# A change to a kernel

A Trainium2 kernel in raw Bass. Each change is traced through the code before it is run; then its result is given, and at the end why.

## The inputs

From the reference program:

~~~python
kernel_name = 'mk_xattn_ffn_d2_seqx_r4_1a9d7b'
~~~

The reference program's inputs, by name, type and shape:

~~~text
x: float32 [4, 512, 512]
ctx_1024: float32 [4, 512, 256]
L0_xattn_in_proj_w: float32 [512, 256]
L0_xattn_conv_w: float32 [512, 4]
L0_xattn_conv_b: float32 [512]
L0_xattn_x_proj_w: float32 [48, 512]
L0_xattn_dt_proj_w: float32 [512, 16]
L0_xattn_dt_proj_b: float32 [512]
L0_xattn_A_log: float32 [512, 16]
L0_xattn_D: float32 [512]
L0_ffn_gate_weight: float32 [64, 512]
L0_ffn_gate_up_proj: float32 [64, 384, 512]
L0_ffn_down_proj: float32 [64, 512, 192]
L0_ffn_similarity: float32 [64, 64]
L1_xattn_Wq: float32 [512, 2048]
L1_xattn_Wk: float32 [256, 2048]
L1_xattn_Wv: float32 [256, 2048]
L1_xattn_Wo: float32 [2048, 512]
L1_xattn_gq: float32 [128]
L1_xattn_gk: float32 [128]
L1_ffn_w1: float32 [2048, 512]
L1_ffn_w2: float32 [512, 2048]
~~~

## The kernel

This version passes the check below. Parts that the changes do not touch are left out, as marked.

~~~python
import concourse.bass as bass
from concourse import mybir
from contextlib import ExitStack
FP32 = mybir.dt.float32
F32R = mybir.dt.float32r
BF16 = mybir.dt.bfloat16
I32 = mybir.dt.int32
U32 = mybir.dt.uint32
ALU = mybir.AluOpType
ACT = mybir.ActivationFunctionType
AX = mybir.AxisListType
P = 128
BATCH, SEQ, DM = 4, 512, 512
ST = SEQ // P
# ... lines 15 to 17 left out
KC = CD // P
DI = 512
EC = DI // P
# ... lines 21 to 24 left out
NG = DS // G
# ... lines 26 to 31 left out
FILLS, FILL, FILL_Y = BATCH * NG // 2 - 1, 14, 5
# ... lines 33 to 35 left out
KVS = BATCH * (SEQ // P) * (NH * HD // DM)
# ... lines 37 to 45 left out
def wait(eng, sem, value):
    if not isinstance(value, int) or value > 0:
        eng.wait_ge(sem, value)
# ... lines 49 to 64 left out
    def sb(self, name, shape, dt=FP32):
        return self.ctx.enter_context(self.nc.sbuf_tensor(name, shape, dt))
    def ps(self, name, shape, dt=FP32):
        return self.ctx.enter_context(self.nc.psum_tensor(name, shape, dt))
    def sem(self, name):
        return self.nc.alloc_semaphore(name)
def make_constants(nc, c):
    const_made = c.const_made
    with nc.Block() as block:
        @block.gpsimd
        def _(pool):
            pool.memset(c.ident[:, :], 0.0).then_inc(const_made, 1)
            pool.memset(c.power[:, :], -0.5)
            pool.wait_ge(const_made, 1)
            pool.affine_select(out=c.ident[:, :], in_=c.ident[:, :], compare_op=ALU.not_equal, fill=1.0,
                               base=0, pattern=[[-1, P]], channel_multiplier=1).then_inc(const_made, 1)
def norm_statistics(nc, c, tag, loads=(), first=0):
    with ExitStack() as ctx:
# ... lines 83 to 93 left out
        def _(dve):
            with dve.Fori(first, NT) as t:
                dve.bn_stats(bn6[:, ds1(t), :].rearrange("p a b -> p (a b)"),
                             c.X[:, ds1(t), :].rearrange("p a b -> p (a b)")).then_inc(stats_made, 1)
# ... lines 98 to 112 left out
def state_space(nc, c, m, d):
    with ExitStack() as ctx:
        p = Pipe(nc, ctx)
        block = ctx.enter_context(nc.Block())
        STEPS = EC * NG
        PAIR = 2 * NG
        GROUPS = BATCH * STEPS // 2
        BR = 3
        w_in = p.sb("w_in", [P, KC, DI])
        w_x = p.sb("w_x", [P, EC, DR + 2 * DS])
        w_dt = p.sb("w_dt", [DR, DI])
# ... lines 124 to 130 stand in the diff
        x_pad = p.sb("x_pad", [P, EC, SEQ + TAPS - 1])
        dbc = p.sb("dbc", [DR + 2 * DS, SEQ])
        pos, mag, den = p.sb("pos", [P, EC, SEQ]), p.sb("mag", [P, EC, SEQ]), p.sb("den", [P, EC, SEQ])
        u, delta, du = p.sb("u", [P, 2, EC, SEQ]), p.sb("delta", [P, 2, EC, SEQ]), p.sb("du", [P, 2, EC, SEQ])
# ... lines 135 to 138 left out
        gate, gated = p.sb("gate", [P, EC, SEQ]), p.sb("gated", [P, 2, SEQ])
        decay = [p.ps(f"ps_decay{i}", [P, G * SEQ]) for i in range(2)]
        ps_y = [p.ps(f"ps_y{i}", [P, SEQ]) for i in range(2)]
        bank = [p.ps(f"ps_a{i}", [P, SEQ]) for i in range(2)]
        first_bank = [bank[0], bank[1], ps_y[0], ps_y[1]]
        x_loaded, small_loaded, filled = p.sem("x_loaded"), p.sem("small_loaded"), p.sem("filled")
        ctx_loaded = [p.sem("ctx_loaded0"), p.sem("ctx_loaded1")]
        x_made, x_copied, diag_made = p.sem("x_made"), p.sem("x_copied"), p.sem("diag_made")
        conv_done, u_made = p.sem("conv_done"), p.sem("u_made")
# ... lines 148 to 154 stand in the diff
        bc_loaded = [p.sem(f"bc_loaded{i}") for i in range(BR)]
        ready = p.sem("ssm_ready")
        decay_made, input_made = p.sem("decay_made"), p.sem("input_made")
        scanned, product_made, product_used = p.sem("scanned"), p.sem("product_made"), p.sem("product_used")
        gate_made, y_summed, y_gated = p.sem("gate_made"), p.sem("y_summed"), p.sem("y_gated")
        y_turned, x_added = p.sem("y_turned"), p.sem("x_added")
        def block_of(q):
            b, s = q // STEPS, q % STEPS
            return b, s, b * EC + s // PAIR * 2 + s % 2
        def group_of(q):
            b, s = q // STEPS, q % STEPS
            return b * (STEPS // 2) + s // 2
        def slot(x, n):
            return x[:, n // EC % 2, n % EC, :]
        def log_part(ec):
            return x_pad[:, ec, TAPS - 1:]
        @block.sync
        def _(sp):
# ... lines 173 to 179 left out
            def load_bc(g):
                b, ng = g // (STEPS // 2), g % NG
# ... lines 182 to 184 left out
                        .rearrange("a n l -> a (n l)").broadcast_to([P, G * SEQ])
                    sp.dma_start(bc[:, g % BR, n, :, :].rearrange("p g l -> p (g l)"), src).then_inc(bc_loaded[g % BR], 16)
            def fill(dram, first, last):
# ... lines 188 to 198 stand in the diff
                sp.dma_start(d_skip[:, :], col(d["d_skip"])).then_inc(small_loaded, 16)
            sp.dma_start(a_log[:, :].rearrange("p (c n) -> p c n", n=DS),
                         d["a_log"].rearrange("(c p) n -> p c n", p=P)).then_inc(small_loaded, 16)
            sp.dma_start(c.X[:, :, :], d["x"].rearrange("(t p) n -> p t n", p=P)).then_inc(x_loaded, 16)
# ... lines 203 to 206 left out
            for g in range(GROUPS):
                b, r = g // (STEPS // 2), g % (STEPS // 2)
# ... lines 209 to 211 left out
                if r == 4 and b + 2 < BATCH:
                    sp.wait_ge(x_made, (b + 1) * EC)
                    load_ctx(b + 2)
                if r == 12 and b + 1 < BATCH:
                    store_bc(b + 1)
                for dram, skip, n in ((m.rows_dram, 0, FILLS * FILL), (m.y_dram, MINT, FILLS * FILL_Y)):
                    first, last = g * n // GROUPS, (g + 1) * n // GROUPS
                    if last > first:
                        fill(dram, skip + first, skip + last)
# ... lines 221 to 223 left out
        def _(pe):
            def project(b, ec, out):
                pe.wait_ge(ctx_loaded[b % 2], b // 2 * 16 + 16)
                for k in range(KC):
                    mm = pe.matmul(out[:, :], w_in[:, k, ec * P:(ec + 1) * P], ctx_t[:, b % 2, k, :],
# ... lines 229 to 235 left out
            def project_u(b, out):
                pe.wait_ge(u_made, b * EC + EC)
                for ec in range(EC):
                    mm = pe.matmul(out[0:DR + 2 * DS, :], w_x[:, ec, :], u[:, b % 2, ec, :], start=ec == 0, stop=ec == EC - 1)
                mm.then_inc(dbc_made, 1)
            def project_dt(b, ec, out):
# ... lines 242 to 257 stand in the diff
                    turn(n - 1, bank[1])
                if s == 16:
                    pe.wait_ge(*((u_made, nn + 3) if more else (x_added, n)))
                    turn(n, bank[1])
                if s == 18:
                    pe.wait_ge(x_added, n + 1)
                    turn(n + 1, bank[1])
# ... lines 265 to 277 stand in the diff
                    project(nb, 3, bank[0])
                if s == 6:
                    pe.wait_ge(x_copied, nn + 3)
                    convolve(0, bank[1])
                if s == 7:
                    pe.wait_ge(x_copied, nn + 4)
                    convolve(1, bank[0])
                if s == 11:
                    pe.wait_ge(u_made, nn + 1)
                    convolve(2, bank[1])
                if s == 12:
                    pe.wait_ge(u_made, nn + 2)
                    convolve(3, bank[0])
                if s == 17:
                    project_u(nb, bank[0])
                if s == 19:
                    project_dt(nb, 0, bank[0])
                if s == 20:
                    pe.wait_ge(x_added, n + 2)
                    project_dt(nb, 1, bank[1])
                if s == 23:
                    pe.wait_ge(pos_made, nn + 1)
                    project_dt(nb, 2, bank[0])
# ... lines 301 to 322 stand in the diff
                pe.wait_ge(product_made, q + 1)
                for g in range(G):
                    mm = pe.matmul(ps_y[e][:, :], c.ident[:, :], c_state[:, q % 2, g, :], start=False, stop=False)
                mm.then_inc(product_used, 1)
                if r >= PAIR - 2:
                    pe.matmul(ps_y[e][:, 0:2], c.ident[:, :], zero2[:, :], start=False, stop=True).then_inc(y_summed, 1)
                also(b, s)
            last = BATCH * EC
            pe.wait_ge(x_added, last - 2)
            turn(last - 2, bank[1])
            turn(last - 1, bank[0])
        @block.scalar
# ... lines 335 to 341 stand in the diff
                act.wait_ge(dbc_stored, b * 16)
                act.wait_ge(v_made, b * EC)
                act.activation(dbc[:, :], out[0:DR + 2 * DS, :], ACT.Copy).then_inc(dbc_copied, 1)
            def keep_u(b, ec, out):
                act.wait_ge(conv_done, b * EC + ec + 1)
                wait(act, y_summed, (b - 1) * EC)
                act.activation(u[:, b % 2, ec, :], out[:, :], ACT.Silu, bias=conv_b[:, ec:ec + 1]).then_inc(u_made, 1)
# ... lines 349 to 357 stand in the diff
                for ec in ecs:
                    act.wait_ge(mag_made, b * EC + ec + 1)
                    act.activation(mag[:, ec, :], mag[:, ec, :], ACT.Exp, scale=-1.0).then_inc(exp_made, 1)
            def logarithms(b, ecs):
                for ec in ecs:
# ... lines 363 to 368 stand in the diff
                    act.wait_ge(normed, 1)
                    wait(act, y_gated, t - EC + 1)
                    act.activation(gate[:, ec, :], c.X[:, t, :], ACT.Silu, scale=c.rstd[:, t:t + 1],
                                   bias=c.nbias[:, t:t + 1]).then_inc(gate_made, 1)
            def decays(q):
                b, s, n = block_of(q)
                act.wait_ge(delta_made, n + 1)
                wait(act, scanned, q - 1)
                for g in range(G):
                    i = n % EC * DS + s % PAIR // 2 * G + g
                    e = act.activation(decay[q % 2][:, g * SEQ + 1:(g + 1) * SEQ], slot(delta, n)[:, 1:], ACT.Exp,
                                       scale=a_neg[:, i:i + 1])
# ... lines 381 to 389 stand in the diff
                if s in (5, 7, 8, 9):
                    ec = (5, 7, 8, 9).index(s)
                    keep_x(nb, ec, bank[ec // 2 % 2 if ec < 3 else 0])
                if s == 21:
                    keep_dbc(nb, bank[0])
                if s == 11:
                    keep_u(nb, 0, bank[1])
                    keep_u(nb, 1, bank[0])
                if s == 16:
                    keep_u(nb, 2, bank[1])
                    keep_u(nb, 3, bank[0])
                if s == 23:
                    parts(nb, 0, bank[0])
                if s == 24:
                    parts(nb, 1, bank[1])
                if s == 25:
                    exponents(nb, (0, 1))
                if s == 26:
                    logarithms(nb, (0, 1))
                if s == 27:
                    parts(nb, 2, bank[0])
                if s == 28:
                    parts(nb, 3, bank[1])
                if s == 29:
# ... lines 414 to 420 stand in the diff
                keep_u(0, ec, first_bank[ec])
            for ec in range(EC):
# ... lines 423 to 431 stand in the diff
                if value > 0:
                    pool_waits(pool, c, sem, value)
# ... lines 434 to 452 stand in the diff
                waits(bc_loaded[g % BR], g // BR * 32 + 32)
                waits(du_made, n + 1)
                waits(scanned, q - 1)
                waits(product_made, q - 2)
                after_sums((q - 3) // STEPS, (q - 3) % STEPS)
                pool.tensor_tensor(out=b_u[:, q % 2, :, :],
                                   in0=slot(du, n).rearrange("p (a l) -> p a l", a=1).broadcast_to([P, G, SEQ]),
                                   in1=bc[:, g % BR, 0, :, :], op=ALU.mult).then_inc(input_made, 1)
            waits(n_eps, 1)
            pool.tensor_tensor(out=c.rstd[:, :], in0=vare[:, :], in1=c.power[:, 0:NT], op=ALU.pow).then_inc(n_rooted, 1)
            for q in range(BATCH * STEPS):
                input_product(q)
        @block.vector
        def _(dve):
            def keep_x_first(ec, out):
                dve.wait_ge(x_made, ec + 1)
                dve.tensor_copy(x_pad[:, ec, TAPS - 1:], out[:, :]).then_inc(x_copied, 1)
# ... lines 470 to 509 stand in the diff
                wait(dve, product_made, q - 1)
                dve.tensor_tensor_scan(state[:, q % 2, :], decay[q % 2][:, :],
                                       b_u[:, q % 2, :, :].rearrange("p g l -> p (g l)"),
# ... lines 513 to 521 left out
            def apply_gate(n):
                dve.wait_ge(y_summed, n + 1)
                dve.wait_ge(gate_made, n + 1)
# ... lines 525 to 587 stand in the diff
                keep_x_first(ec, first_bank[ec])
            dve.wait_ge(x_loaded, 16)
            for t in range(NT):
                dve.bn_stats(bn6[:, t, :], c.X[:, t, :]).then_inc(n_stats, 1)
# ... lines 592 to 595 left out
            dve.wait_ge(n_aggregated, 1)
            dve.tensor_scalar(out=vare[:, :], in0=bn2[:, :, 1], scalar1=EPS, scalar2=None, op0=ALU.add).then_inc(n_eps, 1)
            keep_dbc_first(bank[0])
# ... lines 599 to 620 stand in the diff
        block = ctx.enter_context(nc.Block())
        w_gate = p.sb("w_gate", [P, KD, NE])
        xn_t = p.sb("xn_t", [P, 2, KD, P])
# ... lines 624 to 631 left out
        pieces += [(m.raw_ctx[:, b, :], [flat(m.ctx_t[:, b, h, :, :]) for h in range(2)], m.ctx_here)
                   for b in range(BATCH)]
        @block.gpsimd
        def _(pool):
            for i, (src, out, here) in enumerate(pieces):
                pool_waits(pool, c, kv_high, i + 1)
                pool.tensor_tensor(out=out[1], in0=src, in1=out[0], op=ALU.subtract)
# ... lines 639 to 643 left out
        def _(dve):
            with dve.Fori(0, NT) as t:
                row = lambda x: x[:, ds1(t), :].rearrange("p a l -> p (a l)")
                dve.tensor_scalar(out=row(m.xn), in0=row(c.X), scalar1=c.rstd[:, ds1(t)],
                                  scalar2=c.nbias[:, ds1(t)], op0=ALU.mult, op1=ALU.add).then_inc(normed, 1)
        @block.tensor
        def _(pe):
            pe.wait_ge(gate_loaded, 16)
            for t in range(NT + 1):
                if t < NT:
# ... lines 654 to 656 left out
                    for k in range(KD):
                        tr = pe.transpose(ps_xt[t % 2][:, k * P:(k + 1) * P], m.xn[:, t, k * P:(k + 1) * P],
                                          c.ident[:, :])
                    tr.then_inc(xn_turned, 1)
# ... lines 661 to 670 left out
        def _(act):
            for src, out, here in pieces:
                act.wait_ge(here, 16)
                act.activation(out[0], src, ACT.Copy).then_inc(kv_high, 1)
            for t in range(NT + 1):
                if t < NT:
# ... lines 677 to 679 left out
                    act.activation(xn_t[:, t % 2, :, :].rearrange("p k l -> p (k l)"), ps_xt[t % 2][:, :],
                                   ACT.Copy).then_inc(xn_t_made, 1)
                if t >= 1:
                    act.wait_ge(logits_made, t)
                    act.activation(m.logits[:, t - 1, :], ps_l[(t - 1) % 2][:, :], ACT.Copy)\
                        .then_inc(logits_kept, 1)
def route(nc, c, m):
    with ExitStack() as ctx:
# ... lines 688 to 693 left out
        before = p.sb("before", [P, P], BF16)
# ... lines 695 to 759 left out
        def _(act):
            act.wait_ge(shifted, 1)
            act.activation(m.logits[:, :, :], m.logits[:, :, :], ACT.Exp).then_inc(exp_done, 1)
            for s in range(KVS):
# ... lines 764 to 766 left out
                act.activation(v_out[s % VB][:, :], ps_v[s % VB][:, :], ACT.Copy).then_inc(v_kept, 1)
        @block.vector
        def _(dve):
# ... lines 770 to 777 left out
            dve.tensor_tensor(out=m.logits[:, :, :], in0=m.logits[:, :, :], in1=spread(most[:, :]),
                              op=ALU.subtract).then_inc(shifted, 1)
# ... lines 780 to 803 left out
            def add(out, a, b):
                return dve.tensor_tensor(out=out, in0=a, in1=b, op=ALU.add)
# ... lines 806 to 881 left out
        def _(pe):
# ... lines 883 to 897 left out
            pe.matmul(ps_map[:, :], map_b[:, :], c.ident[0:NE, 0:NE], start=True, stop=True).then_inc(map_spread, 1)
# ... lines 899 to 912 left out
def dispatch(nc, c, m, d):
    with ExitStack() as ctx:
# ... lines 915 to 917 left out
        KB, TB = 6, 2
# ... lines 919 to 955 left out
        def _(pe):
            def turn(s):
                pe.wait_ge(k_normed, s + 1)
                wait(pe, k_kept, s - TB + 1)
                for h in range(ST):
                    tr = pe.transpose(ps_t[s % TB][:, h * P:(h + 1) * P], k_n[:, s % ST, h * P:(h + 1) * P],
                                      c.ident[:, :])
                tr.then_inc(k_turned, 1)
# ... lines 964 to 972 left out
        def _(act):
            def keep(s):
# ... lines 975 to 977 left out
                act.activation(k_out[:, s % ST, :], ps_t[s % TB][:, :], ACT.Copy, scale=gain[:, 0:1]).then_inc(k_kept, 1)
            for j in range(KC):
                act.wait_ge(raw_loaded[j], 16)
                act.activation(m.w_kv[0][:, j, :], raw[j][:, :], ACT.Copy).then_inc(raw_high, 1)
# ... lines 982 to 991 left out
        def _(dve):
# ... lines 993 to 1018 left out
            for j in range(KC):
                dve.wait_ge(raw_high, j + 1)
                dve.tensor_tensor(out=m.w_kv[1][:, j, :], in0=raw[j][:, :], in1=m.w_kv[0][:, j, :],
                                  op=ALU.subtract).then_inc(raw_low, 1)
# ... lines 1023 to 1025 left out
            for t in range(KVS // ST):
                for s in range(t * ST, t * ST + ST):
                    dve.wait_ge(k_squared, s + 1)
                    dve.tensor_reduce(ssum[:, t % 2, s % ST * ST:(s % ST + 1) * ST], by_head(sq[:, s % 2, :]),
                                      AX.X, ALU.add).then_inc(summed, 1)
# ... lines 1031 to 1034 left out
def experts(nc, c, m, d):
    with ExitStack() as ctx:
# ... lines 1037 to 1091 left out
        def _(pool):
            def load_raw(e, slot):
                pool.dma_start(raw_gu[slot][:, :], d["gate_up"][ds1(e), :, :].rearrange("a p f -> (a p) f"))\
                    .then_inc(raw_loaded[slot], 16)
            def load_down(e, slot):
                pool.dma_start(w_dn[:, slot, :, :].rearrange("p k f -> p (k f)"),
                               d["down"][ds1(e), :, :].rearrange("a p f -> (a p) f")).then_inc(dn_loaded[slot], 16)
            def expert(e4, slot, first=False, last=False):
# ... lines 1100 to 1105 left out
                pool_waits(pool, c, raw_loaded[slot], e4 * 16 + 16)
                flat = lambda w: w[:, slot, :, :].rearrange("p k f -> p (k f)")
                pool.tensor_copy(flat(w_gu[0]), raw_gu[slot][:, :]).then_inc(gu_high, 1)
                pool_waits(pool, c, gu_high, e + 1)
                pool.tensor_tensor(out=flat(w_gu[1]), in0=raw_gu[slot][:, :], in1=flat(w_gu[0]),
                                   op=ALU.subtract).then_inc(gu_ready, 1)
# ... lines 1112 to 1114 left out
                pool.wait_ge(dn_loaded[slot], e4 * 16 + 16).then_inc(dn_ready, 1)
# ... lines 1116 to 1124 left out
            def split_heads(kind, j, n, following):
# ... lines 1126 to 1130 left out
                pool.tensor_tensor(out=out_w[:, :, 1, :], in0=raw_w[:, :, :], in1=out_w[:, :, 0, :],
                                   op=ALU.subtract).then_inc(aw_low, 1)
# ... lines 1133 to 1190 left out
        def _(pe):
            for s in (gu_made, hid_turned, out_made):
                pe.sem_inc(s, 2)
            def turn_rows(i, j, par, first=False):
                pe.wait_ge(rows_loaded[par], j * 16 + 16)
                pe.wait_ge(rows_low, i + 1)
                for k in range(KD):
                    tr = pe.transpose(ps_x[par][:, k * P:(k + 1) * P], rows[par][:, k * P:(k + 1) * P],
                                      c.ident[:, :])
                tr.then_inc(rows_turned, 1)
# ... lines 1201 to 1212 left out
            def turn_hidden(i, par):
                pe.wait_ge(hid_made, i + 3)
                pe.wait_ge(hid_t_made, i + 1)
                for k in range(2):
                    tr = pe.transpose(ps_h[par][:, k * P:(k + 1) * P],
                                      hid[par][:, k * FI // 2:(k + 1) * FI // 2], c.ident[:, :])
                tr.then_inc(hid_turned, 1)
# ... lines 1220 to 1244 left out
        def _(act):
            act.sem_inc(rows_high, 2)
            def keep_rows(i, par):
                act.wait_ge(rows_turned, i + 1)
                act.wait_ge(gu_made, i + 1)
                act.activation(rows_t[par][0][:, :, :].rearrange("p k l -> p (k l)"), ps_x[par][:, :],
                               ACT.Copy).then_inc(rows_high, 1)
# ... lines 1252 to 1317 left out
        def _(dve):
            for s in (hid_made, hid_t_made, y_made, rows_low):
                dve.sem_inc(s, 2)
            def low_rows(i, par):
                dve.wait_ge(rows_high, i + 3)
                flat = lambda x: x[:, :, :].rearrange("p k l -> p (k l)")
                dve.tensor_tensor(out=flat(rows_t[par][1]), in0=ps_x[par][:, :], in1=flat(rows_t[par][0]),
                                  op=ALU.subtract).then_inc(rows_low, 1)
# ... lines 1326 to 1387 left out
def attention(nc, c, m, d):
    with ExitStack() as ctx:
# ... lines 1390 to 1422 left out
        high, neg, den, rden = (p.sb(x, [P, ST]) for x in ("high", "neg", "a_den", "rden"))
# ... lines 1424 to 1432 left out
        s_made, high_made, neg_made = p.sem("s_made"), p.sem("high_made"), p.sem("neg_made")
# ... lines 1434 to 1494 left out
        def _(pe):
# ... lines 1496 to 1531 left out
            def turn(pp, k, qt):
# ... lines 1533 to 1535 left out
                for kt in range(ST):
                    tr = pe.transpose(ps_p[qt % 2][:, kt * P:(kt + 1) * P], prob[:, qt, kt * P:(kt + 1) * P],
                                      c.ident[:, :])
                tr.then_inc(p_turned, 1)
# ... lines 1540 to 1558 left out
            def turn_token(pp, k):
                u = pp * U + k
                tok = token_tile(u, 2)
                if tok:
# ... lines 1563 to 1565 left out
                    for i in range(KD):
                        tr = pe.transpose(ps_y[:, i * P:(i + 1) * P], xn[:, i * P:(i + 1) * P], c.ident[:, :])
                    tr.then_inc(t_turned, 1)
# ... lines 1569 to 1571 left out
            def prologue(pe):
                for t in range(ST):
                    pe.wait_ge(f_normed, t + 1)
                    for i in range(KD):
                        tr = pe.transpose(first_banks[t][:, i * P:(i + 1) * P], prob[:, t, i * P:(i + 1) * P],
                                          c.ident[:, :])
                    tr.then_inc(f_turned, 1)
# ... lines 1579 to 1609 left out
        def _(act):
            def copy(out, in_, sem, **kw):
                act.activation(out, in_, ACT.Copy, **kw).then_inc(sem, 1)
# ... lines 1613 to 1628 left out
            def exponent(pp, k, qt):
                n = (pp * U + k) * ST + qt
                act.wait_ge(neg_made, (pp * U + k) * 2 + qt // 2 + 1)
                wait(act, p_turned, n - ST + 1)
                act.activation(prob[:, qt, :], ps_s[qt % 2][:, :], ACT.Exp, scale=q_rs[:, k % 2, qt:qt + 1],
                               bias=neg[:, qt:qt + 1], accum_out=den[:, qt:qt + 1]).then_inc(exp_done, 1)
# ... lines 1635 to 1682 left out
        def _(pool):
            def waits(sem, value):
                pool_waits(pool, c, sem, value)
            def k_part(pp, k):
                u, par = pp * U + k, k % 2
                waits(k_high, u + 1)
                pool.tensor_tensor(out=k_t[1][:, par, :], in0=raw_k[:, par, :], in1=k_t[0][:, par, :],
                                   op=ALU.subtract).then_inc(k_low, 1)
            def v_part(pp, k):
                u, par = pp * U + k, k % 2
                waits(v_high, u + 1)
                pool.tensor_tensor(out=v_s[1][:, par, :], in0=raw_v[:, par, :], in1=v_s[0][:, par, :],
                                   op=ALU.subtract).then_inc(v_low, 1)
            def q_root(pp, k):
                u = pp * U + k
                waits(q_mean, u + 1)
                pool.tensor_tensor(out=q_rs[:, k % 2, :], in0=q_ms[:, :], in1=c.power[:, 0:ST], op=ALU.pow)\
                    .then_inc(q_rooted, 1)
            def normalize(pp, k, qt):
                u = pp * U + k
                waits(rden_made, u * 2 + qt // 2 + 1)
# ... lines 1704 to 1713 left out
            def token_root(pp, k):
                tok = token_tile(pp * U + k, 1)
                if tok:
                    waits(t_eps, tok[0] + 1)
                    pool.tensor_tensor(out=c.rstd[:, tok[1]:tok[1] + 1], in0=vare[:, :], in1=c.power[:, 0:1],
                                       op=ALU.pow).then_inc(t_rooted, 1)
            def ended_root(pp, k):
                b, k = (pp * U + k) // NH - 1, (pp * U + k) % NH - HG
                if b >= 0 and k == ST + 1:
                    waits(e_eps, b + 1)
                    pool.tensor_tensor(out=c.rstd[:, b * ST:(b + 1) * ST], in0=f_vare[:, :], in1=c.power[:, 0:ST],
                                       op=ALU.pow).then_inc(e_rooted, 1)
            def prologue(pool):
                def root(t):
                    waits(f_eps, t + 1)
# ... lines 1729 to 1763 left out
        def _(dve):
            def low(out, ps, hi, waits_for, count, sem):
                dve.wait_ge(waits_for, count)
                dve.tensor_tensor(out=out, in0=ps, in1=hi, op=ALU.subtract).then_inc(sem, 1)
# ... lines 1768 to 1775 left out
            def maxima(pp, k, half):
# ... lines 1777 to 1786 left out
                dve.tensor_tensor(out=neg[:, cols], in0=high[:, cols], in1=q_rs[:, k % 2, cols], op=ALU.mult)\
                    .then_inc(neg_made, 1)
            def reciprocals(pp, k, half):
# ... lines 1790 to 1793 left out
                dve.reciprocal(rden[:, cols], den[:, cols]).then_inc(rden_made, 1)
# ... lines 1795 to 1802 left out
            def add(pp, grp, t, bank=ps_y):
                g, b = pp * 2 + grp, pp // 2
                dve.wait_ge(y_made, g * ST + t + 1)
                x = c.X[:, ds1(b * ST + t), :].rearrange("p a l -> p (a l)")
                dve.tensor_tensor(out=x, in0=bank[:, :], in1=x, op=ALU.add).then_inc(y_added, 1)
# ... lines 1808 to 1818 left out
            def token_stats(pp, k):
                tok = token_tile(pp * U + k, 0)
                if tok:
                    n, t = tok
                    dve.wait_ge(added, (n + 1) * TOPK)
                    dve.bn_stats(bn6[:, :], c.X[:, t, :]).then_inc(t_stats, 1)
# ... lines 1825 to 1830 left out
            def ended_stats(pp, k):
# ... lines 1832 to 1834 left out
                if 0 <= k < ST:
                    n = b * ST + k
                    wait(dve, e_rooted, b)
                    dve.bn_stats(f_bn6[:, k, :], c.X[:, n, :]).then_inc(e_stats, 1)
# ... lines 1839 to 1865 left out
            def prologue(dve):
                def combine(t):
                    for k in range(TOPK):
# ... lines 1869 to 1872 left out
                        dve.scalar_tensor_tensor(out=c.X[:, t, :], in0=first_slot(t, k), scalar=m.weight[:, t, k:k + 1],
                                                 in1=c.X[:, t, :], op0=ALU.mult, op1=ALU.add).then_inc(f_added, 1)
# ... lines 1875 to 1934 left out
def feed_forward(nc, c, m):
    with ExitStack() as ctx:
        p = Pipe(nc, ctx)
        block = ctx.enter_context(nc.Block())
        ident = p.sb("ident_b", [P, P], BF16)
# ... lines 1940 to 1971 left out
        def _(pe):
            def ahead(t, par):
                pe.wait_ge(xq_made, t + 1)
                wait(pe, xq_kept, t)
                for k in range(KD):
                    tr = pe.transpose(ps_x[:, k * P:(k + 1) * P], xq[par][:, k * P:(k + 1) * P], ident[:, :])
# ... lines 1978 to 1985 left out
            def behind(t, par):
                if isinstance(t, int) and t == 0:
                    pe.wait_ge(m.w_here[1], 16)
                for i in range(2):
                    pe.wait_ge((hq_made, hq_half_made)[i], t + 1)
                    wait(pe, hq_kept, t * 2 + i - 1)
                    for k in range(8):
                        tr = pe.transpose(ps_t[i][:, k * P:(k + 1) * P],
# ... lines 1994 to 2078 left out
            def add(t, par):
                dve.wait_ge(y_made, t + 1)
                x = c.X[:, ds1(t), :].rearrange("p a l -> p (a l)")
                dve.scalar_tensor_tensor(out=x, in0=ps_y[:, :], scalar=stat[:, par, 5:6], in1=x,
                                         op0=ALU.mult, op1=ALU.add).then_inc(y_added, 1)
# ... lines 2084 to 2096 left out
        c.X = p.sb("X", [P, NT, DM])
        c.ident = p.sb("ident", [P, P])
# ... lines 2099 to 2202 left out
~~~

## The check

Each version is built for the chip and then run in the instruction-level simulator with its race detector on. The run must end, and the outputs must be finite and agree with the reference within bounds. A version can fail by a data race, a semaphore race, a deadlock, NaN or inf, wrong values, a read of memory that it has not written, or a refusal by the build. The simulator fills memory that was never written with NaN and refuses most reads of bytes that still belong to an earlier tile. The race detector takes semaphore waits and drains, with what follows from them, as order. Queue order serves between TensorE's matmuls and transposes, except in the row-tile case below; on another engine it does not order a compute instruction's write after an earlier compute instruction's read, whatever the distance. It also counts as data races, when nothing orders them, two engines on one PSUM bank and 32-partition quadrant, reads included; two matmuls from different row tiles of one tiling mode into one bank and quadrant; and two Pool instructions in which different Q7 cores both read or both write the same 16 partitions, the cores being counted from each operand's start partition. A wait on an engine's compute instruction covers its earlier compute instructions. Most reads of SBUF or PSUM bytes last written under another tensor's name are refused, padding included.

## Change 1, to the kernel above

~~~diff
--- before.py
+++ after.py
@@ -124,7 +124,7 @@
         conv_w = p.sb("conv_w", [P, EC, TAPS])
         conv_b, dt_b, d_skip = p.sb("conv_b", [P, EC]), p.sb("dt_b", [P, EC]), p.sb("d_skip", [P, EC])
         a_log, a_neg = p.sb("a_log", [P, EC * DS]), p.sb("a_neg", [P, EC * DS])
-        d_diag = p.sb("d_diag", [P, EC, P])
+        d_diag, minus = p.sb("d_diag", [P, EC, P]), p.sb("minus", [P, P])
         zero2, zeros = p.sb("zero2", [P, 2]), p.sb("zeros", [P, DM])
         conv_diag = p.sb("conv_diag", [P, EC * TAPS, P])
         ctx_t = p.sb("ctx_t", [P, 2, KC, SEQ])
@@ -148,7 +148,8 @@
         dbc_made, dbc_copied, dbc_stored = p.sem("dbc_made"), p.sem("dbc_copied"), p.sem("dbc_stored")
         v_made, mag_made, pos_made = p.sem("v_made"), p.sem("mag_made"), p.sem("pos_made")
         exp_made, log_made, den_made = p.sem("exp_made"), p.sem("log_made"), p.sem("den_made")
-        rest_made, both_made = p.sem("rest_made"), p.sem("both_made")
+        sum_made, neg_made = p.sem("sum_made"), p.sem("minus_made")
+        w_in_loaded, conv_loaded = p.sem("w_in_loaded"), p.sem("conv_loaded")
         delta_made, du_made, a_exp = p.sem("delta_made"), p.sem("du_made"), p.sem("a_exp")
         n_stats, n_aggregated, n_eps, n_rooted = (p.sem(x) for x in ("n0_stats", "n0_aggregated", "n0_eps", "n0_rooted"))
         normed = p.sem("n0_made")
@@ -188,11 +189,11 @@
                 n = last - first
                 sp.dma_start(dram[first * P:last * P, :].rearrange("(t p) n -> p t n", p=P),
                              zeros[:, :].rearrange("p (a n) -> p a n", a=1).broadcast_to([P, n, DM])).then_inc(filled, 16)
-            sp.dma_start(w_in[:, :, :], d["in_proj"].rearrange("(c p) e -> p c e", p=P)).then_inc(small_loaded, 16)
+            sp.dma_start(w_in[:, :, :], d["in_proj"].rearrange("(c p) e -> p c e", p=P)).then_inc(w_in_loaded, 16)
             load_ctx(0)
+            sp.dma_start(conv_w[:, :, :], d["conv_w"].rearrange("(c p) k -> p c k", p=P)).then_inc(conv_loaded, 16)
             sp.dma_start(w_x[:, :, :], d["x_proj"].rearrange("(c p) e -> p c e", p=P)).then_inc(small_loaded, 16)
             sp.dma_start(w_dt[:, :], d["dt_proj"]).then_inc(small_loaded, 16)
-            sp.dma_start(conv_w[:, :, :], d["conv_w"].rearrange("(c p) k -> p c k", p=P)).then_inc(small_loaded, 16)
             with nc.allow_non_contiguous_dma(reason="one value a partition"):
                 sp.dma_start(conv_b[:, :], col(d["conv_b"])).then_inc(small_loaded, 16)
                 sp.dma_start(dt_b[:, :], col(d["dt_b"])).then_inc(small_loaded, 16)
@@ -242,16 +243,33 @@
                 pe.wait_ge(dbc_copied, b + 1)
                 pe.matmul(out[:, :], w_dt[:, ec * P:(ec + 1) * P], dbc[0:DR, :], start=True, stop=True).then_inc(v_made, 1)
             def turn(n, out):
+                b, ec = n // EC, n % EC
+                pe.wait_ge(x_loaded, 16)
+                pe.matmul(out[:, :].rearrange("p (j l) -> p j l", j=ST), c.ident[:, :],
+                          c.X[:, b * ST:(b + 1) * ST, ec * P:(ec + 1) * P], start=True, stop=False)
                 pe.wait_ge(y_gated, n + 1)
                 for j in range(ST):
-                    tr = pe.transpose(out[:, j * P:(j + 1) * P], gated[:, n % 2, j * P:(j + 1) * P], c.ident[:, :])
+                    tr = pe.matmul(out[:, j * P:(j + 1) * P], gated[:, n % 2, j * P:(j + 1) * P], c.ident[:, :],
+                                   start=False, stop=j == ST - 1)
                 tr.then_inc(y_turned, 1)
+            def sum_up(b, ec, out):
+                n = b * EC + ec
+                pe.wait_ge(log_made, n + 1)
+                pe.wait_ge(den_made, n + 1)
+                pe.wait_ge(pos_made, n + 1)
+                pe.matmul(out[:, :], c.ident[:, :], log_part(ec), start=True, stop=False)
+                pe.matmul(out[:, :], c.ident[:, :], mag[:, ec, :], start=False, stop=False)
+                pe.matmul(out[:, :], minus[:, :], den[:, ec, :], start=False, stop=False)
+                pe.matmul(out[:, :], c.ident[:, :], pos[:, ec, :], start=False, stop=True).then_inc(sum_made, 1)
+            def emptied(n):
+                pe.wait_ge(delta_made, n + 1)
+                pe.wait_ge(du_made, n + 1)
             def also(b, s):
                 nb, n = b + 1, b * EC
                 nn = nb * EC
                 more = nb < BATCH
                 if b and s == 0:
-                    pe.wait_ge(pos_made, n + 4)
+                    emptied(n + 3)
                     turn(n - 2, bank[1])
                 if b and s == 2:
                     pe.wait_ge(x_added, n - 1)
@@ -265,13 +283,16 @@
                 if not more:
                     return
                 if s == 1:
-                    pe.wait_ge(pos_made, n + 3)
+                    emptied(n + 2)
                     project(nb, 0, bank[0])
                 if s == 3:
                     pe.wait_ge(x_copied, nn + 1)
                     project(nb, 1, bank[0])
                 if s == 4:
-                    pe.wait_ge(*((x_added, n) if b else (pos_made, EC)))
+                    if b:
+                        pe.wait_ge(x_added, n)
+                    else:
+                        emptied(EC - 1)
                     project(nb, 2, bank[1])
                 if s == 5:
                     pe.wait_ge(x_copied, nn + 2)
@@ -301,22 +322,38 @@
                 if s == 24:
                     pe.wait_ge(pos_made, nn + 2)
                     project_dt(nb, 3, bank[1])
-            pe.wait_ge(small_loaded, 128)
+                if s == 26:
+                    pe.wait_ge(pos_made, nn + 3)
+                    sum_up(nb, 0, bank[0])
+                if s == 27:
+                    pe.wait_ge(pos_made, nn + 4)
+                    sum_up(nb, 1, bank[1])
+                if s == 29:
+                    emptied(nn)
+                    sum_up(nb, 2, bank[0])
+                if s == 30:
+                    emptied(nn + 1)
+                    sum_up(nb, 3, bank[1])
+            pe.wait_ge(w_in_loaded, 16)
             for ec in range(EC):
                 project(0, ec, first_bank[ec])
             pe.wait_ge(diag_made, 1)
             for ec in range(EC):
                 pe.wait_ge(x_copied, ec + 1)
                 convolve(ec, first_bank[ec])
+            pe.wait_ge(small_loaded, 96)
             project_u(0, bank[0])
             for ec in range(EC):
                 project_dt(0, ec, first_bank[ec])
+            pe.wait_ge(neg_made, 1)
+            for ec in range(EC):
+                sum_up(0, ec, first_bank[ec])
             for q in range(BATCH * STEPS):
                 b, s, n = block_of(q)
                 e, r = s % 2, s % PAIR
                 if r == e:
                     if n < 2:
-                        pe.wait_ge(pos_made, EC)
+                        emptied(EC - 1)
                     else:
                         pe.wait_ge(y_gated, n - 1)
                     pe.matmul(ps_y[e][:, :], d_diag[:, n % EC, :], slot(u, n), start=True, stop=False)
@@ -335,7 +372,7 @@
         def _(act):
             def keep_x(b, ec, out):
                 act.wait_ge(x_made, b * EC + ec + 1)
-                act.wait_ge(delta_made, (b - 1) * EC + ec + 1)
+                act.wait_ge(sum_made, (b - 1) * EC + ec + 1)
                 act.activation(x_pad[:, ec, TAPS - 1:], out[:, :], ACT.Copy).then_inc(x_copied, 1)
             def keep_dbc(b, out):
                 act.wait_ge(dbc_made, b + 1)
@@ -349,9 +386,8 @@
             def parts(b, ec, out):
                 n = b * EC + ec
                 act.wait_ge(v_made, n + 1)
-                wait(act, both_made, n - EC + 1)
+                wait(act, sum_made, n - EC + 1)
                 wait(act, den_made, n - EC + 1)
-                wait(act, delta_made, n - EC + 1)
                 act.activation(mag[:, ec, :], out[:, :], ACT.Abs, bias=dt_b[:, ec:ec + 1]).then_inc(mag_made, 1)
                 act.activation(pos[:, ec, :], out[:, :], ACT.Relu, bias=dt_b[:, ec:ec + 1]).then_inc(pos_made, 1)
             def exponents(b, ecs):
@@ -363,6 +399,15 @@
                     act.wait_ge(exp_made, b * EC + ec + 1)
                     act.wait_ge(conv_done, b * EC + ec + 1)
                     act.activation(log_part(ec), mag[:, ec, :], ACT.Ln, bias=1.0).then_inc(log_made, 1)
+            def keep_delta(b, ec, out):
+                act.wait_ge(sum_made, b * EC + ec + 1)
+                act.activation(slot(delta, b * EC + ec), out[:, :], ACT.Copy).then_inc(delta_made, 1)
+            def keep_sum(n, out):
+                b, ec = n // EC, n % EC
+                act.wait_ge(y_turned, n + 1)
+                act.wait_ge(gate_made, b * EC + EC)
+                act.activation(c.X[:, b * ST:(b + 1) * ST, ec * P:(ec + 1) * P],
+                               out[:, :].rearrange("p (j l) -> p j l", j=ST), ACT.Copy).then_inc(x_added, 1)
             def gates(b, ecs):
                 for ec in ecs:
                     t = b * ST + ec
@@ -381,9 +426,22 @@
                 e.then_inc(decay_made, 1)
             def also(b, s):
                 nb = b + 1
+                n = b * EC
+                if b and s == 1:
+                    keep_delta(b, 2, bank[0])
+                if b and s == 2:
+                    keep_delta(b, 3, bank[1])
+                if b and s == 4:
+                    keep_sum(n - 2, bank[1])
+                if b and s == 6:
+                    keep_sum(n - 1, bank[1])
+                if s == 20:
+                    keep_sum(n, bank[1])
+                if s == 22:
+                    keep_sum(n + 1, bank[1])
                 if s == 3:
                     gates(b, (0, 1))
-                if s == 6:
+                if s == 10:
                     gates(b, (2, 3))
                 if nb == BATCH:
                     return
@@ -414,7 +472,10 @@
                     exponents(nb, (2, 3))
                 if s == 30:
                     logarithms(nb, (2, 3))
-            act.wait_ge(small_loaded, 128)
+                    keep_delta(nb, 0, bank[0])
+                if s == 31:
+                    keep_delta(nb, 1, bank[1])
+            act.wait_ge(small_loaded, 96)
             act.activation(a_neg[:, :], a_log[:, :], ACT.Exp).then_inc(a_exp, 1)
             act.wait_ge(ready, 1)
             for ec in range(EC):
@@ -423,9 +484,14 @@
                 parts(0, ec, first_bank[ec])
             exponents(0, range(EC))
             logarithms(0, range(EC))
+            for ec in range(EC):
+                keep_delta(0, ec, first_bank[ec])
             for q in range(BATCH * STEPS):
                 decays(q)
                 also(q // STEPS, q % STEPS)
+            last = BATCH * EC
+            keep_sum(last - 2, bank[1])
+            keep_sum(last - 1, bank[0])
         @block.gpsimd
         def _(pool):
             def waits(sem, value):
@@ -434,19 +500,13 @@
             def after_sums(b, s):
                 n = (b + 1) * EC
                 if b > 0 and s == 0:
-                    waits(delta_made, b * EC + 4)
-                if b > 0 and s == 1:
                     waits(du_made, b * EC + 4)
                 if b < 0 or b + 1 == BATCH:
                     return
                 if s in (26, 30):
-                    waits(both_made, n + (s - 26) // 2 + 2)
-                if s in (27, 31):
-                    waits(rest_made, n + (s - 27) // 2 + 2)
-                if s == 28:
-                    waits(delta_made, n + 2)
-                if s == 29:
-                    waits(du_made, n + 2)
+                    waits(den_made, n + (s - 26) // 2 + 2)
+                if s in (28, 29, 31):
+                    waits(du_made, n + (28, 29, 31).index(s) + 1)
             def input_product(q):
                 b, s, n = block_of(q)
                 g = group_of(q)
@@ -470,40 +530,18 @@
             def keep_dbc_first(out):
                 dve.wait_ge(dbc_made, 1)
                 dve.tensor_copy(dbc[:, :], out[0:DR + 2 * DS, :]).then_inc(dbc_copied, 1)
-            def boths(b, ecs):
-                for ec in ecs:
-                    n = b * EC + ec
-                    dve.wait_ge(exp_made, n + 1)
-                    dve.wait_ge(pos_made, n + 1)
-                    dve.tensor_tensor(out=pos[:, ec, :], in0=pos[:, ec, :], in1=mag[:, ec, :], op=ALU.add)\
-                        .then_inc(both_made, 1)
-            def deltas(b, ecs):
-                for ec in ecs:
-                    n = b * EC + ec
-                    dve.wait_ge(both_made, n + 1)
-                    dve.wait_ge(rest_made, n + 1)
-                    dve.tensor_tensor(out=slot(delta, n), in0=pos[:, ec, :], in1=log_part(ec), op=ALU.add)\
-                        .then_inc(delta_made, 1)
-            def dus(b, ecs):
-                for ec in ecs:
-                    n = b * EC + ec
-                    dve.wait_ge(delta_made, n + 1)
-                    dve.wait_ge(u_made, n + 1)
-                    wait(dve, input_made, (b - 1) * STEPS)
-                    dve.tensor_tensor(out=slot(du, n), in0=slot(delta, n), in1=slot(u, n), op=ALU.mult)\
-                        .then_inc(du_made, 1)
+            def make_du(b, ec, out):
+                n = b * EC + ec
+                dve.wait_ge(sum_made, n + 1)
+                dve.wait_ge(delta_made, n + 1)
+                dve.wait_ge(u_made, n + 1)
+                wait(dve, input_made, (b - 1) * STEPS)
+                dve.tensor_tensor(out=slot(du, n), in0=out[:, :], in1=slot(u, n), op=ALU.mult).then_inc(du_made, 1)
             def dens(b, ecs):
                 for ec in ecs:
                     dve.wait_ge(exp_made, b * EC + ec + 1)
                     dve.tensor_scalar(out=den[:, ec, :], in0=mag[:, ec, :], scalar1=1.0, scalar2=-1.0,
                                       op0=ALU.add, op1=ALU.add).then_inc(den_made, 1)
-            def rests(b, ecs):
-                for ec in ecs:
-                    n = b * EC + ec
-                    dve.wait_ge(den_made, n + 1)
-                    dve.wait_ge(log_made, n + 1)
-                    dve.tensor_tensor(out=log_part(ec), in0=log_part(ec), in1=den[:, ec, :], op=ALU.subtract)\
-                        .then_inc(rest_made, 1)
             def scan(q):
                 dve.wait_ge(decay_made, q + 1)
                 dve.wait_ge(input_made, q + 1)
@@ -525,63 +563,46 @@
                 wait(dve, y_turned, n - 1)
                 dve.tensor_tensor(out=gated[:, n % 2, :], in0=ps_y[n % 2][:, :], in1=gate[:, n % EC, :], op=ALU.mult)\
                     .then_inc(y_gated, 1)
-            def add(n, out):
-                b, ec = n // EC, n % EC
-                dve.wait_ge(y_turned, n + 1)
-                dve.wait_ge(gate_made, b * EC + EC)
-                x = c.X[:, b * ST:(b + 1) * ST, ec * P:(ec + 1) * P]
-                dve.tensor_tensor(out=x, in0=out[:, :].rearrange("p (j l) -> p j l", j=ST), in1=x, op=ALU.add)\
-                    .then_inc(x_added, 1)
             def also(b, s):
                 n, nb = b * EC, b + 1
                 if b and s == 0:
                     apply_gate(n - 1)
-                    deltas(b, (2, 3))
-                if b and s == 1:
-                    add(n - 2, bank[1])
-                    dus(b, (2, 3))
-                if b and s == 3:
-                    add(n - 1, bank[1])
+                    make_du(b, 3, bank[1])
                 if s == PAIR - 1:
                     apply_gate(n)
                 if s == PAIR:
                     apply_gate(n + 1)
-                if s == 17:
-                    add(n, bank[1])
-                if s == 19:
-                    add(n + 1, bank[1])
                 if s == STEPS - 1:
                     apply_gate(n + 2)
                 if nb == BATCH:
                     return
                 if s == 26:
                     dens(nb, (0, 1))
-                    boths(nb, (0, 1))
-                if s == 27:
-                    rests(nb, (0, 1))
                 if s == 28:
-                    deltas(nb, (0, 1))
+                    make_du(nb, 0, bank[0])
                 if s == 29:
-                    dus(nb, (0, 1))
+                    make_du(nb, 1, bank[1])
                 if s == 30:
                     dens(nb, (2, 3))
-                    boths(nb, (2, 3))
                 if s == 31:
-                    rests(nb, (2, 3))
+                    make_du(nb, 2, bank[0])
             dve.memset(x_pad[:, :, 0:TAPS - 1], 0.0)
             dve.memset(zero2[:, :], 0.0)
             dve.memset(zeros[:, :], 0.0)
             for i in range(2):
                 edge = dve.memset(decay[i][:, :].rearrange("p (g l) -> p g l", g=G)[:, :, 0:1], 0.0)
             edge.then_inc(ready, 1)
-            dve.wait_ge(small_loaded, 128)
+            dve.wait_ge(conv_loaded, 16)
             for i in range(EC * TAPS):
                 diag = dve.tensor_scalar(out=conv_diag[:, i, :], in0=c.ident[:, :],
                                          scalar1=conv_w[:, i // TAPS, i % TAPS:i % TAPS + 1], scalar2=None, op0=ALU.mult)
+            diag.then_inc(diag_made, 1)
+            dve.wait_ge(small_loaded, 96)
             for ec in range(EC):
-                diag = dve.tensor_scalar(out=d_diag[:, ec, :], in0=c.ident[:, :], scalar1=d_skip[:, ec:ec + 1],
-                                         scalar2=None, op0=ALU.mult)
-            diag.then_inc(diag_made, 1)
+                dve.tensor_scalar(out=d_diag[:, ec, :], in0=c.ident[:, :], scalar1=d_skip[:, ec:ec + 1],
+                                  scalar2=None, op0=ALU.mult)
+            dve.tensor_scalar(out=minus[:, :], in0=c.ident[:, :], scalar1=-1.0, scalar2=None, op0=ALU.mult)\
+                .then_inc(neg_made, 1)
             dve.wait_ge(a_exp, 1)
             dve.tensor_scalar(out=a_neg[:, :], in0=a_neg[:, :], scalar1=-1.0, scalar2=None, op0=ALU.mult)
             for ec in range(EC):
@@ -599,22 +620,16 @@
             dve.wait_ge(n_rooted, 1)
             dve.scalar_tensor_tensor(out=c.nbias[:, :], in0=bn2[:, :, 0], scalar=-1.0, in1=c.rstd[:, :],
                                      op0=ALU.mult, op1=ALU.mult).then_inc(normed, 1)
-            for ecs in ((0, 1), (2, 3)):
-                dens(0, ecs)
-                boths(0, ecs)
-                rests(0, ecs)
-                deltas(0, ecs)
-                dus(0, ecs)
+            dens(0, range(EC))
+            for ec in range(EC):
+                make_du(0, ec, first_bank[ec])
             scan(0)
             for q in range(BATCH * STEPS):
                 if q + 1 < BATCH * STEPS:
                     scan(q + 1)
                 product(q)
                 also(q // STEPS, q % STEPS)
-            last = BATCH * EC
-            apply_gate(last - 1)
-            add(last - 2, bank[1])
-            add(last - 1, bank[0])
+            apply_gate(BATCH * EC - 1)
 def router_logits(nc, c, m, d):
     with ExitStack() as ctx:
         p = Pipe(nc, ctx)
~~~

### Trace

1. Hunks in order.
- New SBUF tile `minus` [P, P]; semaphores `sum_made`, `neg_made`, `w_in_loaded`, `conv_loaded` replace `rest_made`, `both_made`.
- SP: `w_in` and `conv_w` get their own semaphores.
- PE: `turn` now accumulates X and `gated` in PSUM; new `sum_up` (bank[0], bank[1], `first_bank`) and `emptied`; waits on `pos_made` become `emptied`; the prologue waits are split.
- ACT: `keep_x` and `parts` wait on `sum_made`; new `keep_delta`, `keep_sum`; `gates(b, (2, 3))` moves from s 6 to s 10.
- Pool: `after_sums` waits on `du_made`, `den_made`.
- DVE: `make_du` reads PSUM; `boths`, `deltas`, `rests`, `add` are removed; `minus` is written; schedule changes.

2. Constants. EC = 4. STEPS = 32, since `s == STEPS - 1` and `s == 31` are both the end of a batch. So NG = 8 and PAIR = 16.

3. Load counts. `small_loaded` had 8 DMAs (128). Two move away, leaving w_x, w_dt, conv_b, dt_b, d_skip, a_log: 6 × 16 = 96, the full count. `project` follows `w_in_loaded` 16, `conv_diag` follows `conv_loaded` 16, and `project_u` follows the 96.

4. `minus`. DVE writes it and increments `neg_made`. PE waits `neg_made, 1` before the first `sum_up`. That wait also covers the earlier DVE writes of `d_diag`, read in the q loop. The names `ssm`-side `"minus_made"` and `"sum_made"` differ from the other printed semaphore names.

5. Values. The old delta was (pos + mag) + (log − den). `sum_up` forms log + mag − den + pos, the same sum. In `turn`, out[l, j, c] = X[l, b·4+j, ec·128+c], plus gatedᵀ from `lhsT = gated`. The first matmul has start=True and writes all 512 columns, so the bits are set and the later matmuls add.

6. Prologue. `sum_up(0, ec)` waits `pos_made, ec+1`, the last ACT read of `first_bank[ec]`. `keep_delta` waits `sum_made`; `make_du` waits `delta_made`, so ACT and DVE do not share the bank at once. PE then waits `emptied(3)` before the `d_diag` matmul into ps_y. Closed by `du_made` 4.

7. Can the steady schedule make progress? Take b = 0, nb = 1, nn = 4. A wait is placed in each engine's program as follows.
- PE step s: waits `product_made, q+1`, then `also(b, s)`.
- DVE step s: `scan(q+1)`, `product(q)`, `also`. `scan(q+1)` needs `decays(q+1)` from ACT, which comes after ACT `also(s)`.
- So DVE `product(s)` needs ACT `also(s)` finished, and PE `also(s)` needs `product(s)`. ACT `also(s)` can therefore depend only on PE `also(s−1)` or earlier, and on DVE `also(s−1)` or earlier.

8. PE `also(0, 26)` runs `pe.wait_ge(pos_made, nn + 3)` = 7, then `sum_up(1, 0, bank[0])`. `pos_made` is 4 after the prologue; `parts(1,0)` at ACT s 23 gives 5, `parts(1,1)` at s 24 gives 6, `parts(nb, 2, bank[0])` at ACT s 27 gives 7. Is ACT `also(27)` reachable while PE stands in `also(26)`? ACT `also(27)` follows `decays(27)`, which waits `scanned, 26`, that is scan(25), long done. `parts(1,2)` waits `v_made` 7 (PE s 23), `sum_made` 3, `den_made` 3: all met. ACT may run one step ahead, so 7 arrives. `den_made` 5 comes from DVE `also(26)`, after product(26), and needs `exp_made` from ACT s 25. `log_made` 5 comes at ACT s 26. PE passes s 26.

9. PE `also(0, 27)` needs product(27), so scan(28), so decays(28), after ACT `also(27)`: met. It waits `pos_made` 8 from `parts(1,3)` at ACT `also(28)`, which needs `v_made` 8 (PE s 24): met. `sum_made` reaches 6.

10. DVE `also(0, 28)` runs `make_du(nb, 0, bank[0])` with n = 4: `dve.wait_ge(delta_made, n + 1)` = 5. `delta_made` is 4 after the prologue. The next increment is `keep_delta(nb, 0, bank[0])`, which the diff places under `if s == 30:` of ACT, after `logarithms(nb, (2, 3))`. Can ACT reach `also(30)` while DVE stands in `also(28)`?
- DVE at that point has issued scan(0) to scan(29), so `scanned` is at most 30 (one increment per scan, as the waits `scanned, q - 1` imply; that line is left out).
- `decays(29)` waits `scanned` 28, `decays(30)` waits 29: both met. `delta_made, n+1` for q = 30 is block 0·4 + 1·2 + 0 = 2, so 3: met.
- ACT `also(29)`: `exponents(1,(2,3))` needs `mag_made` 8: met. `also(30)`: `logarithms` needs `exp_made` 8 and `conv_done` 8: met. `keep_delta(1,0)` needs `sum_made` 5: met.
`delta_made` becomes 5 and `make_du(1,0)` runs; no cycle here.

11. DVE step 29: scan(30) needs decays(30), done, and `input_made` 31. Pool q = 30 waits `scanned` 29, `product_made` 28, `after_sums(0, 27)` none: met. product(29) runs. Then `make_du(nb, 1, bank[1])` waits `delta_made` 6, from `keep_delta(nb, 1, bank[1])` at ACT `also(31)`. That follows `decays(31)`, waiting `scanned` 30, i.e. scan(29): met. `sum_made` 6 is met. `du_made` becomes 6.

12. PE s 29: `emptied(4)` met; `sum_up(1,2)` waits `den_made` 7, from `dens(nb,(2,3))` at DVE `also(30)`. DVE step 30 needs scan(31) and product(30). The waits of `product` are left out. It writes `c_state[:, q % 2]`, last read by PE at q = 28, done. Pool q = 31 waits `du_made` 5: met. DVE reaches `also(30)`; PE passes s 29 and s 30 (`emptied(5)` met in step 11). `sum_made` reaches 8.

13. DVE step 31: scan(32) needs decays(32): `delta_made` 5 and `scanned` 31, met; Pool q = 32 waits `du_made` 6, met. product(31) runs. `apply_gate(2)` needs `y_summed` 3 (PE q = 30) and `y_turned` 1: met. Then `make_du(nb, 2, bank[0])` waits `delta_made` 7. The source is `keep_delta(b, 2, bank[0])` at ACT `also(1, 1)`, q = 33, after `decays(33)`, which waits `scanned` 32, i.e. scan(31): issued. `delta_made` 6 met. So 7 arrives.

14. DVE step 32: scan(33); Pool q = 33 has `after_sums(0,30)`: `den_made` 8, met. product(32), `apply_gate(3)`, then `make_du(1,3)` waits `delta_made` 8 from ACT `also(1,2)`, after `decays(34)`, which waits `scanned` 33, scan(32): done. It arrives. PE `emptied(7)` and `turn(2, bank[1])` follow; `keep_sum(2)` at ACT s 4 precedes PE s 2's `x_added` 3. ACT s 4 follows decays(36), needing `scanned` 35, scan(34) in DVE step 33: reachable, and `gates` at s 3 needs `y_gated` 2 at most. PE s 2 passes.

15. PE s 4 waits `x_added` 4 from ACT s 6. ACT s 5 comes first: `keep_x(2, 0)` needs `x_made` 9 (PE s 1): met. `keep_sum(3)` needs `y_turned` 4: met. PE s 16 `turn(n)`; PE s 18 waits `x_added` n+1 from ACT s 20, after decays(20), needing scan(18): reachable. PE s 20 waits n+2 from ACT s 22. ACT s 21 `keep_dbc` needs `dbc_made` (PE s 17): met. In batch 0, product(20) may wait for PE q = 18's use, issued before `also(18)`. No cycle.

16. Races. `keep_x` overwrites `log_part` after `sum_made`; `parts` overwrites mag and pos after `sum_made` and `den_made`. `dens` rewrites den after `exp_made`, which follows `parts` and so `sum_made`. `keep_delta` overwrites `delta` of batch b−2, read by ACT `decays`; `sum_up` follows `log_made`, a later ACT instruction, which covers them. `keep_sum` writes X after `gate_made` and `y_turned`. `project_dt(nb,3,bank[1])` waits `pos_made`. `project(nb,0,bank[0])` waits `emptied(n+2)`. The last `turn(15, bank[0])` follows `emptied(14)`? For b = 3 `also` returns before s 1, but `emptied(n+3)` at s 0 covers it. `gates(b,(2,3))` at s 10 precedes `apply_gate` of n+2.

17. Weighing. The schedule is tight but each wait traced is reachable. The riskiest new access is DVE reading the bank ACT reads in `keep_delta`, closed by `dve.wait_ge(delta_made, n + 1)`. The forecast is a pass.

Verdict before the run: it passes the check (chance of passing: 66 in 100).

### Result

The version passed the check.

## Why change 1 passed

A near version failed with a data race:

~~~text
PsumBankConflict: PSUM bank conflict (core 0): DVE READ(ps_a0) and the earlier Activation READ(ps_a0) both use PSUM bank 6, partitions 0-31, and nothing orders them: the earlier instruction is Activation instruction #22 and engine DVE is only synchronized with Activation instructions through #18.
Prior Instruction I-1370 : ACT Activation wait:S[sum_made]>=1 out=[dt.float32@delta_set:[[4096, 128], [1, 512]]] in=[dt.float32@ps_a0_set:[[512, 128], [1, 512]], 0, 1, 0] func=ActivationFunctionType.Copy  update:S[delta_made]++1
[cut]
~~~

From that version to this one:

~~~diff
--- before.py
+++ after.py
@@ -251,5 +251,5 @@
                 for j in range(ST):
                     tr = pe.matmul(out[:, j * P:(j + 1) * P], gated[:, n % 2, j * P:(j + 1) * P], c.ident[:, :],
-                                   start=False, stop=True)
+                                   start=False, stop=j == ST - 1)
                 tr.then_inc(y_turned, 1)
             def sum_up(b, ec, out):
@@ -534,4 +534,5 @@
                 n = b * EC + ec
                 dve.wait_ge(sum_made, n + 1)
+                dve.wait_ge(delta_made, n + 1)
                 dve.wait_ge(u_made, n + 1)
                 wait(dve, input_made, (b - 1) * STEPS)
~~~

`sum_up` leaves delta in a PSUM bank, and two engines read it there: ACT in `keep_delta` and DVE in `make_du`. Both are released by the same `sum_made` count, so nothing else separates them. The passing kernel had no such pair, because DVE computed `delta` and `du` from SBUF.

The rule is in the check's list and in the Trainium skill, page "PSUM — Partial Sum Buffer". Two engines on one bank and 32-partition quadrant collide, read against read included, and on trn2 colliding readers mostly got wrong data.

The line that keeps it right is `dve.wait_ge(delta_made, n + 1)` in `make_du`. `delta_made` is incremented on the ACT copy itself, so DVE reads the bank only after that copy completes.

The near version lacks this line. Its other difference, the stop flag in `turn`, concerns neither of the two reads. Its message names the earlier access: I-1370, the ACT Copy from `ps_a0` into `delta` with `wait:S[sum_made]>=1`, which is `keep_delta(0, 0, ...)` on `first_bank[0]` = `bank[0]`. The DVE read of `ps_a0` is likely `make_du(0, 0, ...)`, since the message is cut. DVE was synchronized with ACT only through #18, and the copy is #22. Message and skill page agree. The pass is a simulator result; the chip was not run.

The trace in hindsight. The forecast was right. Steps 6 and 17 decided it: `make_du` waits `delta_made` before reading the bank that ACT copies.

Step 7's bound on ACT holds: ACT `also(s)` precedes `decays(s+1)`, for which `scan(s+1)` waits, and `product(s)` and PE's `also(s)` come after that scan. It does not limit how far PE or DVE may wait on ACT. Step 8's "ACT may run one step ahead" understates that lead: steps 10, 11 and 13 to 15 have DVE or PE wait on ACT two steps later, which `wait(act, scanned, q - 1)` in `decays` allows.

Step 4 compared only printed semaphore names. Steps 10, 12 and 15 rested on the left-out increment of `scanned` and the left-out waits of `product`. The pass settles the deadlock doubt in the simulator.

To carry over. When a change leaves a result in PSUM for both ACT and DVE to read, check that one reader waits on the other's completion semaphore, not only on the matmul's. Two reads of one bank and quadrant by different engines are a conflict when nothing orders them.
